# A change to a kernel

A Trainium2 kernel in raw Bass. Each change is traced through the code before it is run; then its result is given, and at the end why.

## The inputs

The reference program's inputs, by name, type and shape:

~~~text
L0_attn_hidden_states: float32 [1, 1024, 512]
L0_attn_wq: float32 [512, 512]
L0_attn_bq: float32 [512]
L0_attn_wk: float32 [512, 512]
L0_attn_bk: float32 [512]
L0_attn_wv: float32 [512, 512]
L0_attn_bv: float32 [512]
L0_attn_wl: float32 [512, 512]
L0_attn_bl: float32 [512]
L0_ffn_k0: bool [512, 512]
L0_ffn_s0: float32 []
L0_ffn_k1: bool [512, 512]
L0_ffn_s1: float32 []
L0_ffn_k2: bool [512, 512]
L0_ffn_s2: float32 []
L1_attn_Wq: float32 [512, 512]
L1_attn_Wk: float32 [512, 512]
L1_attn_Wv: float32 [512, 512]
L1_attn_Wo: float32 [512, 512]
L1_ffn_gate_w: float32 [16, 512]
L1_ffn_w_gate_up: float32 [16, 256, 512]
L1_ffn_w_down: float32 [16, 512, 128]
L1_ffn_shared_w_gate_up: float32 [1024, 512]
L1_ffn_shared_w_down: float32 [512, 512]
~~~

## The kernel

This version passes the check below. Parts that the changes do not touch are left out, as marked.

~~~python
from contextlib import ExitStack
import concourse.bass as bass
from concourse import mybir
F32 = mybir.dt.float32
F32R = mybir.dt.float32r
BF16 = mybir.dt.bfloat16
U8 = mybir.dt.uint8
U32 = mybir.dt.uint32
I32 = mybir.dt.int32
ALU = mybir.AluOpType
ACT = mybir.ActivationFunctionType
AX = mybir.AxisListType.X
P = 128
# ... lines 14 to 16 left out
G = 4
H = 32
HD = D // H
# ... lines 20 to 30 left out
CH = 16
NCH = P // CH
# ... lines 33 to 35 left out
ITEMS = ([("shared", 0, e) for e in range(SE)] + [("shared", 1, 0)] + [("block", b) for b in range(NB - 8)]
         + [("shared", 1, 1)] + [("block", b) for b in range(NB - 8, NB)] + [("shared", 1, e) for e in range(2, SE)])
LAST = ITEMS.index(("block", NB - 1))
class Ring:
# ... lines 40 to 49 left out
    def filled(self, engine, name):
        n = self.number[name]
        engine.wait_ge(self.full, n + 1)
        return self.banks[n % len(self.banks)]
    def take(self, engine, name):
        return self.filled(engine, name)
    def drained(self, engine, name):
        engine.wait_ge(self.free, self.number[name] + 1)
def build(nc, x, wq, wk, wv, bias, k0, k1, k2, s0, s1, s2, aq, ak, av, ao, gate, experts, shared,
          rope_c, factor_c, table_c, out, xs, ys):
    with ExitStack() as ctx:
# ... lines 61 to 64 left out
        banks = [ctx.enter_context(nc.psum_tensor(f"bank{i}", [P, 512], F32)) for i in range(8)]
# ... lines 66 to 69 left out
        XR = sb("XR", [P, 2 * DC * G * P], F32R)
        XT = XR[:, :].rearrange("p (a c n) -> p a c n", a=2, c=DC)
        with nc.sbuf_tensor("RPF", [P, 8192], F32) as RPF:
# ... lines 73 to 88 left out
        small = sb("small", [P, 4, CH], F32)
        hmax = sb("hmax", [P, H], F32)
        before = sb("before", [P, P], BF16)
# ... lines 92 to 97 left out
        with nc.sbuf_tensor("FP", [P, 18432], F32) as FP:
# ... lines 99 to 108 left out
        vT = FP[:, 14336:14336 + P * (HD + 1)].rearrange("p (s d) -> p s d", d=HD + 1)
        diagonals = WF[:, 6 * DC * D:8 * DC * D]
        kdiag = [t[:, a:a + 2048] for t, a in ((WF, 6 * DC * D), (WF, 7 * DC * D), (FP, 0), (FP, 2048), (RPF, 3264))]
        vdiag = [RPF[:, 1088 * n:1088 * n + 1088] for n in range(3)]
# ... lines 113 to 115 left out
        x1T = [XT, QS[:, 8320:12416].rearrange("p (a c n) -> p a c n", a=2, c=DC)]
# ... lines 117 to 139 left out
        coT = XT2[:, 1]
        places = [[slice(4 * P * (2 * n + b), 4 * P * (2 * n + b + 1)) for b in range(2)] for n in range(2)]
        relay_in = [[ys[rows, :].bitcast(F32R).rearrange("(d m) n -> d (m n)", m=4) for rows in of] for of in places]
        relay = [[ys[rows, :].rearrange("(x b m) n -> b x m n", b=4, m=4) for rows in of] for of in places]
        wblock = [FP[:, c:c + WCOLS] for c in (14336, 14336 + WCOLS, 0, WCOLS, 8704, 8704 + WCOLS)]
        xblock = FP[:, 3072:5120].rearrange("p (b n) -> p b n", b=XB_)
        xbT = FP[:, 5120:6144].rearrange("p (b c n) -> p b c n", b=2, c=DC)
        yblock = FP[:, 6144:7680].rearrange("p (b n) -> p b n", b=YB_)
        sg = FP[:, 7680:8704].rearrange("p (b n) -> p b n", b=2)
        gathered = FP[:, 8704:14336].rearrange("p (b n) -> p b n", b=YG)
        ac = FP[:, 17408:17920]
        diagonal = FP[:, WCOLS:WCOLS + TOP * G * P].rearrange("p (n q) -> p n q", q=P)
        ab = FP[:, 17920:18176].rearrange("p (b n) -> p b n", b=2)
        gates = FP[:, 17408:17472]
        table = FP[:, 17920:17920 + TABLE]
        rank, first, full, block_no = (table[:, a:b] for a, b in ((0, E), (E, E + E * E), (E + E * E, E + E * E + T),
                                                                 (E + E * E + T, TABLE)))
        lg, l2, tmp = (FP[:, 8704 + 128 * n:8832 + 128 * n].rearrange("p (t e) -> p t e", e=E) for n in range(3))
        oh, oslot = (FP[:, a:a + 256].rearrange("p (k t e) -> p k t e", k=TOP, e=E) for a in (9088, 9344))
        ranks = FP[:, 9600:9600 + (T + 1) * E].rearrange("p (t e) -> p t e", e=E)
        nblocks, base, ends = (FP[:, 9744 + E * n:9744 + E * (n + 1)] for n in range(3))
        over = FP[:, 9792:9920].rearrange("p (e k) -> p e k", k=T)
        firsts = FP[:, 9920:10176].rearrange("p (e f) -> p e f", f=E)
        passed = FP[0:1, 10176:10176 + NB * E].rearrange("p (b e) -> p b e", e=E)
        ownf = FP[0:1, 10688:10688 + NB]
        held = FP[:, 12288:14336].rearrange("p (j n) -> p j n", j=G)
        lgT = FP[0:E, 10816:10816 + T * P]
        slotf = FP[:, 10752:10768].rearrange("p (k t) -> p k t", k=TOP)
        tiny = FP[:, 18240:18280].rearrange("p (a t) -> p a t", t=T)
        XT3 = [RP[:, a:a + 4096].rearrange("p (a c n) -> p a c n", a=2, c=DC) for a in (4096, 0)]
        ah = XR[:, 0:2048].rearrange("p (b a n) -> p b a n", b=2, a=2)
        gr = XR[:, 2048:2048 + 2 * DC * E].rearrange("p (a c e) -> p a c e", a=2, c=DC)
        zeros = RP[:, 6144:8192].bitcast(F32)
        V = Ring(banks[0:2], sem("vbank_full"), sem("vbank_free"))
        A = Ring(banks[2:4], sem("abank_full"), sem("abank_free"))
        C = Ring(banks[4:6], sem("cbank_full"), sem("cbank_free"))
        S = Ring(banks[6:8], sem("sbank_full"), sem("sbank_free"))
        R = Ring(banks[6:8], sem("rbank_full"), sem("rbank_free"))
# ... lines 178 to 183 stand in the diff
        wa_in = [sem(f"wa_in{n}") for n in range(3)]
        k_in = [sem(f"k_in{n}") for n in range(3)]
        wc_in = [sem(f"wc_in{n}") for n in range(4)]
        shared_in = [sem(f"shared_in{n}") for n in range(2)]
        wblock_in = [sem(f"wblock_in{n}") for n in range(WB)]
        xblock_in = [sem(f"xblock_in{n}") for n in range(XB_)]
        yblock_out = [sem(f"yblock_out{n}") for n in range(YB_)]
        tile_gathered = [sem(f"tile_gathered{t}") for t in range(T)]
        zeros_ready = sem("zeros_ready")
        zeroed = sem("zeroed")
        picked_ready = sem("picked_ready")
        slots_ready = sem("slots_ready")
        owner_ready = sem("owner_ready")
        scattered = sem("scattered")
        xt_high = sem("xt_high")
        silu_done = sem("silu_done")
        diagonals_ready = sem("diagonals_ready")
        routed_added = sem("routed_added")
        combined = sem("combined")
        XBank = Ring(banks[0:1], sem("xtbank_full"), sem("xtbank_free"))
        YBank = Ring(banks[1:2], sem("ybank_full"), sem("ybank_free"))
        consts_in = sem("consts_in")
        bias_in = sem("bias_in")
        gate_in = sem("gate_in")
        out_done = sem("out_done")
        w_high = sem("w_high")
        w_split = sem("w_split")
        wo_split = sem("wo_split")
        k_ready = sem("k_ready")
        dve = sem("dve_step")
        act_step = sem("act_step")
        pool = sem("pool_step")
        small_ready = sem("small_ready")
        ident_ready = sem("ident_ready")
        masks_ready = sem("masks_ready")
        pads_ready = sem("pads_ready")
        x_ready = sem("x_ready")
        stats_ready = sem("stats_ready")
        offset_ready = sem("offset_ready")
# ... lines 223 to 238 left out
        vdiag_in = [sem(f"vdiag_in{n}") for n in range(3)]
# ... lines 240 to 255 left out
        def chunk(k):
            return divmod(k, NCH)
        def key_slot(k):
            return (k % 2, k // 2 + 1) if k < NCH + 2 else (2 + (k - NCH - 2) % 3, (k - NCH - 2) // 3 + 1)
        tiles_between = [(1, n, j) for n in range(3) for j in range(G)]
        tiles_of = [tiles_between[a:b] for a, b in ((2, 4), (4, 6), (6, 8), (8, 9), (9, 10), (10, 11), (11, 12))]
        def window(i):
# ... lines 263 to 265 left out
            if prev < cur:
                return slice(prev, cur + 1, cur - prev), P
            return slice(cur, prev + 1, prev - cur), 0
# ... lines 269 to 278 left out
        def _(pe):
# ... lines 280 to 290 left out
            def tokens(j):
                return [[XT[:, a, c, j * P:(j + 1) * P] for c in range(DC)] for a in range(2)]
            def every_fourth(j):
                return [[XT[:, a, c, j:G * P:G] for c in range(DC)] for a in range(2)]
# ... lines 295 to 298 left out
            def project(g, n, j, at=0, count=3 * DC):
                if at == 0:
                    pe.wait_ge(w_split, 1 + n)
                    V.drained(pe, ("x", g * G + (G - 1 if n == 2 else j)))
                    A.fill(pe, ("rows", g, n, j))
                b = A.banks[A.number["rows", g, n, j] % 2]
# ... lines 305 to 307 left out
                if at + count == 3 * DC:
                    mm.then_inc(A.full, 1)
            def to_heads(ring, g, n, *which):
                src = (qrow, krow, vrow)[n][g]
                A.drained(pe, ("rows", g, n, G - 1))
                for a in which:
                    b = ring.fill(pe, ("heads", g, n, a))
# ... lines 315 to 317 left out
            def scores(k):
                g, c = chunk(k)
# ... lines 320 to 328 left out
            def values(k):
                pe.wait_ge(vdiag_in[k % 3], 16 * 4 * (k // 3 + 1))
                pe.wait_ge(pt_ready, k + 1)
                b = S.fill(pe, ("values", k))
                n = 4 * (HD + 1)
                vals = vdiag[k % 3].rearrange("p (g s d) -> p g s d", g=4, s=CH)
# ... lines 335 to 338 left out
                mm.then_inc(S.full, 1)
            def contexts(g, *which):
                S.drained(pe, ("values", g * NCH + NCH - 1))
                for a in which:
                    b = V.fill(pe, ("context", g, a))
                    for m in range(4):
                        mm = nc.tensor.transpose(b[:, m * P:(m + 1) * P], cx[:, :, 4 * a + m], ident[:, :])
                    mm.then_inc(V.full, 1)
            def turn_x1(t):
                pe.wait_ge(x_ready, t + 1)
                transpose_row(("x1", t), X[:, t, :])
            def hidden(g, layer, *which):
                src = (x1T, h1)[layer][g]
                pe.wait_ge(k_ready, 1 if layer == 0 else 1 + DC)
                if layer == 0:
                    V.drained(pe, ("x1", g * G + G - 1))
                else:
                    pe.wait_ge(h_ready, (2 * g + 1) * DC)
                for o in which:
                    b = A.fill(pe, ("hidden", g, layer, o))
                    product(b[:, :], [(K[layer][:, c, o * P:(o + 1) * P], src[:, a, c, :]) for c in range(DC) for a in range(2)])\
                        .then_inc(A.full, 1)
            def last_layer(g, *which):
                pe.wait_ge(h_ready, (2 * g + 2) * DC)
                pe.wait_ge(k_ready, 1 + 2 * DC)
                ring = (V, A)[g]
                for j in which:
                    b = ring.fill(pe, ("ffn", g * G + j))
                    product(b[:, :], [(h2[g][:, a, c, j * P:(j + 1) * P], K[2][:, c, :]) for c in range(DC) for a in range(2)])\
                        .then_inc(ring.full, 1)
            pe.wait_ge(ident_ready, 2)
            pe.wait_ge(x_in[0], 16)
            for j in range(G):
                transpose_row(("x", j), X[:, j, :])
            for j in range(G):
                project(0, 0, j)
            for j in range(G):
                project(0, 1, j)
                to_heads(V, 0, 0, 2 * j, 2 * j + 1)
            for j in range(G):
                project(0, 2, j)
                to_heads(V, 0, 1, *range(3 * j, min(3 * j + 3, H // 4)))
            pe.wait_ge(x_in[1], 16)
            for j in range(0, G, 2):
                transpose_row(("x", G + j), X[:, G + j, :])
                transpose_row(("x", G + j + 1), X[:, G + j + 1, :])
                to_heads(S, 0, 2, j, j + 1)
                scores(j // 2)
            project(*tiles_between[0])
            project(*tiles_between[1])
            for k in range(2 * NCH):
                if k + 2 < 2 * NCH:
                    scores(k + 2)
                if k < 3:
                    project(*tiles_of[k][0])
                elif k < 5:
                    if k == 4:
                        pe.wait_ge(pads_ready, 3)
                    for part in range(2):
                        project(*tiles_of[k][0], 3 * part, 3)
                        to_heads(V, 1, k - 3, 2 * part, 2 * part + 1)
                elif k < 7:
                    project(*tiles_of[k][0])
                elif k == 7:
# ... lines 403 to 413 stand in the diff
                if k < 3:
                    project(*tiles_of[k][1])
                elif k < 5:
# ... lines 417 to 424 stand in the diff
                return slice(KS * hh, KS * hh + rows)
            def turn_x(t):
                pe.wait_ge(x_ready, T + t + 1)
                b = U.fill(pe, ("x2", t))
                for c in range(DC):
                    mm = nc.tensor.transpose(b[:, c * P:(c + 1) * P], X[:, t, c * P:(c + 1) * P], ident[:, :])
                mm.then_inc(U.full, 1)
            def part_of(ring, name, terms, at, count):
                b = ring.fill(pe, name) if at == 0 else ring.banks[ring.number[name] % len(ring.banks)]
                for n in range(at, at + count):
                    mm = nc.tensor.matmul(b[:, :], *terms[n], start=(n == 0), stop=(n == len(terms) - 1))
                if at + count == len(terms):
                    mm.then_inc(ring.full, 1)
            def project2(t, n, at=0, count=3 * DC):
                if at == 0:
                    U.drained(pe, ("x2", t))
                    if n == 2:
                        pe.wait_ge(w_split, 4)
                    else:
                        pe.wait_ge(kq_split, (8, 4)[n])
                part_of(R, ("qkv", t, n), split_terms(turned_parts(x2T[t]), chunks(wsplit((1, 2, 0).index(n)))), at, count)
            def turn_rotated(t, n):
                pe.wait_ge(rotated, 2 * t + 2 - n)
                b = U.fill(pe, ("turned", t, n))
                for c in range(DC):
                    mm = nc.tensor.transpose(b[:, c * P:(c + 1) * P], rowf[:, c * P:(c + 1) * P], ident[:, :])
                mm.then_inc(U.full, 1)
            def turn_maxima(t, f):
                pe.wait_ge(max_ready, 2 * t + f + 1)
                b = U.fill(pe, ("mx", t, f))
                nc.tensor.transpose(b[0:H, 0:P], mx.rearrange("p a l r -> p (a l r)"), ident[:, :]).then_inc(U.full, 1)
            def context_rows(ring, i, a):
                pe.wait_ge(ctx_ready, 2 * i + a + 1)
                b = ring.fill(pe, ("context2", i, a))
                for m in range(4):
                    mm = nc.tensor.transpose(b[:, m * P:(m + 1) * P], cT[:, (4 * a + m) * P:(4 * a + m + 1) * P], ident[:, :])
                mm.then_inc(ring.full, 1)
            def turn_context(rows, ring, i):
# ... lines 463 to 472 left out
            def row_scores(i, s):
# ... lines 474 to 476 left out
                slots, _ = window(i)
# ... lines 478 to 511 left out
            contexts(1, 0, 1)
            hidden(0, 1, 0)
            contexts(1, 2, 3)
# ... lines 515 to 519 left out
            turn_x1(G)
            turn_x1(G + 1)
            project2(0, 0)
            turn_x1(G + 2)
            turn_x1(G + 3)
# ... lines 525 to 539 left out
            for i in range(-1, T):
                t, r, d = i + 2, i + 1, i - 1
                for s in range(8):
# ... lines 543 to 566 left out
                    if (i, s) == (-1, 7):
                        A.drained(pe, ("ffn", T - 1))
# ... lines 569 to 616 left out
            def up(k):
                if ITEMS[k][0] == "shared":
                    _, g, e = ITEMS[k]
# ... lines 620 to 622 left out
                    for part in range(2):
                        bank = A.fill(pe, ("up", k, part))
                        w = [[m[:, c, part, :] for c in range(DC)] for m, _ in halves(e)]
                        product(bank[:, :], split_terms(w, x3)).then_inc(A.full, 1)
                else:
# ... lines 628 to 630 left out
                    bank = A.fill(pe, ("up", k, 0))
# ... lines 632 to 634 left out
                    mm.then_inc(A.full, 1)
            def down(k):
                if ITEMS[k][0] == "shared":
                    _, g, e = ITEMS[k]
# ... lines 639 to 641 left out
                    (_, dh), (_, dl) = halves(e)
# ... lines 643 to 648 left out
                else:
                    b = ITEMS[k][1]
                    A.drained(pe, ("up", k, 0))
# ... lines 652 to 682 left out
        def _(sp):
# ... lines 684 to 710 left out
            V.drained(sp, ("heads", 0, 1, H // 4 - 1))
            sp.wait_ge(diag_zero, 1)
            for k in range(2 * NCH):
                g, c = chunk(k)
                if 2 <= k < NCH + 2:
                    C.filled(sp, ("scores", k - 2))
                elif k >= NCH + 5:
                    C.filled(sp, ("scores", k - 3))
                if k == NCH:
                    V.drained(sp, ("heads", 1, 1, H // 4 - 1))
                if k == NCH + 2:
                    sp.wait_ge(diag_zero, 3)
                if k == NCH + 4:
                    sp.wait_ge(diag_zero, 4)
                slot, _ = key_slot(k)
                for j in range(G):
                    rows = slice(32 * j, 32 * j + HD)
                    sp.dma_start(kdiag[slot][rows, 512 * j:512 * j + 512].rearrange("p (g n) -> p g n", g=4),
                                 kT[rows].rearrange("p (g a) h -> p g (a h)", g=4)[:, :, P * c:P * c + P]).then_inc(kdiag_in[slot], 16)
                if k == NCH + 4:
                    load_kernel(1, k1)
            load_kernel(2, k2)
            C.filled(sp, ("scores", 2 * NCH - 1))
# ... lines 734 to 753 left out
            for t in range(T):
                relay_rows(t, 1)
                relay_rows(t, 0)
                if t == 1:
                    A.filled(sp, ("hidden", 1, 1, DC - 1))
# ... lines 759 to 785 left out
        def _(v):
# ... lines 787 to 793 left out
            def tile_parts(j):
                return [XT[:, a, :, j * P:(j + 1) * P] for a in range(2)]
            def every_fourth(j):
                return [XT[:, a, :, j:G * P:G] for a in range(2)]
# ... lines 798 to 803 left out
            def low_xt(name, parts, ring=V):
                b = ring.take(v, name)[:, :].rearrange("p (c n) -> p c n", c=DC)
                hi, lo = parts
                highs[0] += 1
                v.wait_ge(xt_high, highs[0])
                tt(lo, b, hi.bitcast(F32), ALU.subtract).then_inc(ring.free, 1)
# ... lines 810 to 815 left out
            def low_piece(m):
                n, q = 1, slice(m % 4 * D, m % 4 * D + D)
# ... lines 818 to 825 left out
            def rows_biased(g, n, j):
                v.wait_ge(bias_in, 16)
                b = A.filled(v, ("rows", g, n, j))
# ... lines 829 to 833 left out
                tt(dst, b[:, :].rearrange(turned, d=HD), bias_n.rearrange(turned, d=HD), ALU.add).then_inc(A.free, 1)
# ... lines 835 to 840 left out
            def shift(k):
# ... lines 842 to 845 left out
                tt(sc[k % 2], b, small[:, 0, :].rearrange("p (s a) -> p s a", a=1).broadcast_to([P, CH, H]), ALU.subtract)\
                    .then_inc(C.free, 1)
            def turn_weights(k):
                v.wait_ge(expd, k + 1)
                if k >= 2:
                    S.drained(v, ("values", k - 2))
                nc.vector.transpose(pT[:, k % 2], sc[k % 2]).then_inc(pt_ready, 1)
            def contexts(k):
                _, c = chunk(k)
                b = S.take(v, ("values", k))[:, 0:CH * (HD + 1)].rearrange("p (a g d) -> p a g d", a=4, g=4)
                r = small[:, 2 + k % 2, :].rearrange("p (a g d) -> p a g d", a=4, g=4)
                own(nc.vector.reciprocal(r, b[:, :, :, HD:HD + 1]))
                tt(cx.rearrange("p (g a) d -> p a g d", g=4)[:, 4 * c:4 * c + 4], b[:, :, :, 0:HD],
                   r.broadcast_to([P, 4, 4, HD]), ALU.mult).then_inc(S.free, 1)
# ... lines 860 to 864 left out
            def first_stats(g, *which):
                V.drained(v, ("context", g, HD // 4 - 1))
                for j in which:
                    ins = stats(g * G + j)
                    if j < G - 1:
                        ins.then_inc(dve, 1)
                        steps[0] += 1
                    else:
                        ins.then_inc(stats_ready, 1)
            def hidden_low(g, layer, *which):
                dst = (h1, h2)[layer][g]
                for o in which:
                    A.drained(v, ("hidden", g, layer, o))
                    tt(dst[:, 1, o, :], hf[g][:, o % 2, :], dst[:, 0, o, :].bitcast(F32), ALU.subtract).then_inc(h_ready, 1)
            def ffn_out(g, *which):
                ring = (V, A)[g]
# ... lines 881 to 892 left out
            def rates(tiles, batch):
                v.wait_ge(std_ready, batch + 1)
                own(nc.vector.reciprocal(rstd[:, tiles], std[:, tiles]))
                nc.vector.scalar_tensor_tensor(offset[:, tiles], mv[:, tiles, 0], -1.0, rstd[:, tiles], ALU.mult, ALU.mult)\
                    .then_inc(offset_ready, 1)
            for j in range(G):
                low_xt(("x", j), every_fourth(j))
# ... lines 900 to 906 left out
            rows_biased(0, 0, 3)
            v.wait_ge(consts_in, CONSTS)
            nc.vector.memset(minus[:, DC:DC + 1], -1.0).then_inc(small_ready, 1)
            nc.vector.tensor_scalar(minus[:, 0:DC], factor[:, 1, :], -1.0, None, ALU.mult).then_inc(small_ready, 1)
            for j in range(G):
                rows_biased(0, 1, j)
            for j in range(G):
                rows_biased(0, 2, j)
            def values_out(ring, g, a):
                b = ring.take(v, ("heads", g, 2, a))
                nc.vector.tensor_copy(vT[:, :, 4 * a:4 * a + 4].rearrange("p s h -> p h s"),
                                      b[:, :].rearrange("p (h s) -> p h s", h=4)).then_inc(ring.free, 1)
            V.drained(v, ("heads", 0, 1, H // 4 - 1))
            for j in range(G):
                low_xt(("x", G + j), every_fourth(j))
                if j == 1:
                    for a in range(HD // 4):
                        values_out(S, 0, a)
                    shift(0)
            rows_biased(*tiles_between[0])
            for k in range(2 * NCH):
                if k + 1 < 2 * NCH:
                    shift(k + 1)
                if k == 0:
                    rows_biased(*tiles_between[1])
                turn_weights(k)
                if k == 3:
                    v.wait_ge(zeroed, 16 * ((NB + 3) // 4))
                if k < 3:
                    rows_biased(*tiles_of[k][0])
                if k == 7:
                    v.wait_ge(vdiag_in[(NCH - 1) % 3], 16 * 4 * ((NCH - 1) // 3 + 1))
                    values_out(A, 1, 1)
                    values_out(A, 1, 3)
                if k >= 1:
                    contexts(k - 1)
                if k < 7:
                    rows_biased(*tiles_of[k][-1])
# ... lines 945 to 958 stand in the diff
                name = ("qkv", t, n)
                b = R.take(v, name)[:, :].rearrange("p (h d) -> p h d", d=HD)
                o = rh.rearrange("p (h d) -> p h d", d=HD)
                r = rt.rearrange("p (h d) -> p h d", d=HD)
                cos, sin = (rope[:, t, a:a + 1, :].broadcast_to([P, H, HD]) for a in range(2))
                k = HD // 2
                if (t, n) != (0, 1):
                    v.wait_ge(rotated, 2 * t + 1 - n)
                tt(r, b, cos, ALU.mult).then_inc(turned_halves, 1)
                tt(o[:, :, 0:k], b[:, :, k:HD], sin[:, :, 0:k], ALU.mult).then_inc(turned_halves, 1)
                if n == 1 and 1 <= t <= 3:
                    R.drained(v, ("qkv", t - 1, 2))
                tt(o[:, :, k:HD], b[:, :, 0:k], sin[:, :, k:HD], ALU.mult).then_inc(R.free, 1)
            def rope_sum(t, n):
                R.drained(v, ("qkv", t, n))
                if n == 0:
                    U.filled(v, ("turned", t, 1))
                elif t >= 1:
                    U.filled(v, ("turned", t - 1, 0))
                tt(rowf.rearrange("p (c x m) -> p c m x", c=4, m=4), rh.rearrange("p (c m x) -> p c m x", c=4, m=4),
                   rt.rearrange("p (c m x) -> p c m x", c=4, m=4), ALU.add).then_inc(rotated, 1)
            def parts_low(t, n):
                b = U.take(v, ("turned", t, n))
                v.wait_ge(parts_high, 2 * t + 2 - n)
                tt(parts(t, n)[:, 1, :], b[:, :], parts(t, n)[:, 0, :].bitcast(F32), ALU.subtract).then_inc(U.free, 1)
            def low_dense(name, lo, hi):
                b = U.take(v, name)[:, :].rearrange("p (c n) -> p c n", c=DC)
                highs[0] += 1
                v.wait_ge(xt_high, highs[0])
                tt(lo, b, hi.bitcast(F32), ALU.subtract).then_inc(U.free, 1)
            def context_divided(ring, i, a):
                b = ring.take(v, ("context2", i, a))[:, :].rearrange("p (h r) -> p h r", r=32)
                r = hsum[:, a, :].rearrange("p (h r) -> p h r", r=1)
                own(nc.vector.reciprocal(r, b[:, :, HD:HD + 1]))
                turned = co.rearrange("p (c m e d) -> p m c e d", c=4, m=4, e=2)
                for m in range(2):
                    g = slice(8 * m, 8 * m + 8)
# ... lines 996 to 1013 left out
            def row_maxima(i, s):
                n = P if i == 0 else 2 * P
                _, m0 = window(i)
# ... lines 1017 to 1038 left out
            def low_x1(*tiles):
                for t in tiles:
                    low_xt(("x1", t), [x1T[1][:, a, :, t % G * P:(t % G + 1) * P] for a in range(2)])
# ... lines 1042 to 1045 left out
            for o in range(DC):
                hidden_low(0, 1, o)
                first_stats(1, o)
            rates(slice(G, T), 1)
            ffn_out(0, 0)
            rates(slice(0, 1), 2)
# ... lines 1052 to 1054 left out
            rates(slice(1, G), 3)
# ... lines 1056 to 1078 left out
            for i in range(-1, T):
                t, r, d = i + 2, i + 1, i - 1
                for s in range(8):
# ... lines 1082 to 1106 left out
                    if (i, s) == (-1, 6):
                        rates(slice(G, T), 4)
# ... lines 1109 to 1119 left out
            rates(slice(0, T - 1), 5)
            low_dense(("co", T - 1), ca[1], ca[0])
            def low_x3(*tiles):
                for t in tiles:
                    low_xt(("x3", t), [XT3[t // G][:, a, :, t % G * P:(t % G + 1) * P] for a in range(2)], x3_ring(t))
# ... lines 1125 to 1135 left out
            rates(slice(T - 1, T), 6)
# ... lines 1137 to 1189 left out
            for k, item in enumerate(ITEMS):
                if item == ("shared", 0, SE - 2):
                    shared_low(SE - 1)
                if k + 1 < len(ITEMS) and ITEMS[k + 1][0] == "block":
                    b = ITEMS[k + 1][1]
                    bank = XBank.take(v, ("xblock", b))[:, :].rearrange("p (c n) -> p c n", c=DC)
                    if b >= 2:
                        A.filled(v, ("up", item_of[b - 2], 0))
                    nc.vector.tensor_copy(xbT[:, b % 2], bank).then_inc(XBank.free, 1)
                v.wait_ge(silu_done, k + 1)
                if item[0] == "shared":
                    bank = A.filled(v, ("up", k, 1))
# ... lines 1202 to 1204 left out
                    tt(ac, sg[:, k % 2, :], bank[:, :], ALU.mult).then_inc(A.free, 2)
                    A.drained(v, ("up", k, 1))
# ... lines 1207 to 1210 left out
                else:
                    bank = A.filled(v, ("up", k, 0))
                    v.wait_ge(down_done, k - 1)
                    tt(ab[:, k % 2, :], sg[:, k % 2, 0:P], bank[:, P:2 * P], ALU.mult).then_inc(A.free, 1)
# ... lines 1215 to 1231 left out
                elif k == len(ITEMS) - 1:
                    combine(3)
            def last_stats(tiles, batch):
# ... lines 1235 to 1241 left out
                q = slice(tiles[0], tiles[-1] + 1)
                own(nc.vector.reciprocal(rstd[:, q], std[:, q]))
                nc.vector.scalar_tensor_tensor(offset[:, q], mv[:, q, 0], -1.0, rstd[:, q], ALU.mult, ALU.mult).then_inc(offset_ready, 1)
# ... lines 1245 to 1252 left out
        def _(s):
# ... lines 1254 to 1259 left out
            def high_piece(m):
                n, q = (0, 2, 1)[m // 4], slice(m % 4 * D, m % 4 * D + D)
                s.wait_ge(wc_in[n], 16 if n == 1 else 16 * DC)
                act(W[:, 2 * n, q], raw_c[n][:, q], ACT.Copy).then_inc(w_high, 1)
            def roots(tiles, batch):
                s.wait_ge(stats_ready, batch + 1)
                act(std[:, tiles], mv[:, tiles, 1], ACT.Sqrt, bias=epst[:, 0:1]).then_inc(std_ready, 1)
            def normalise(t):
                act(X[:, t, :], X[:, t, :], ACT.Identity, scale=rstd[:, t:t + 1], bias=offset[:, t:t + 1]).then_inc(x_ready, 1)
            def high_xt(name, hi, ring=V):
                b = ring.filled(s, name)[:, :].rearrange("p (c n) -> p c n", c=DC)
                act(hi, b, ACT.Copy).then_inc(xt_high, 1)
            def high_x(t):
                high_xt(("x", t), XT[:, 0, :, t % G:G * P:G])
# ... lines 1274 to 1278 left out
            def heads_out(ring, g, n, *which):
                dst = (qT[g], kT, vT)[n]
                for a in which:
                    b = ring.take(s, ("heads", g, n, a))
                    act(dst[:, :, 4 * a:4 * a + 4].rearrange("p s h -> p h s"), b[:, :].rearrange("p (h s) -> p h s", h=4),
                        ACT.Copy).then_inc(ring.free, 1)
            def exponentials(k):
                C.drained(s, ("scores", k))
                act(sc[k % 2], sc[k % 2], ACT.Exp, scale=SCALE).then_inc(expd, 1)
            def conn_weights(n, c=0):
                s.wait_ge(k_in[n], 16)
                if n == 0:
                    act(K[0][:, :, :], kraw[:, :, :], ACT.Identity, scale=2.0, bias=minus[:, DC:DC + 1]).then_inc(k_ready, 1)
                else:
                    act(K[n][:, c, :], kraw[:, c, :], ACT.Identity, scale=factor[:, 0, c:c + 1], bias=minus[:, c:c + 1])\
                        .then_inc(k_ready, 1)
            def load_piece(m):
                n, c = (0, 2)[m // 4], m % 4
                nc.scalar.dma_start(raw_c[n][:, c * D:(c + 1) * D], (ak, aq)[m // 4][c * P:(c + 1) * P, :]).then_inc(wc_in[n], 16)
            s.wait_ge(w_split, 3)
            V.drained(s, ("x", G - 1))
            heads_out(V, 0, 0, *range(H // 4))
            heads_out(V, 0, 1, *range(H // 4))
            for j in range(G):
                high_x(G + j)
            exponentials(0)
            def hidden_out(g, layer, *which):
                dst = (h1, h2)[layer][g]
                for o in which:
                    n = (2 * g + layer) * DC + o
                    b = A.take(s, ("hidden", g, layer, o))
                    if n >= 2:
                        s.wait_ge(h_ready, n - 1)
                    act(dst[:, 0, o, :], b[:, :], ACT.Relu, scale=scales[:, layer:layer + 1]).then_inc(act_step, 1)
                    act(hf[g][:, o % 2, :], b[:, :], ACT.Relu, scale=scales[:, layer:layer + 1]).then_inc(A.free, 1)
            for k in range(NCH - 1):
                exponentials(k + 1)
                if k == 3:
                    V.drained(s, ("x", T - 1))
                    heads_out(V, 1, 0, *range(H // 4))
                elif k == 4:
                    s.wait_ge(kdiag_in[1], 16 * G * (NCH // 2))
                    heads_out(V, 1, 1, *range(H // 4))
# ... lines 1322 to 1350 stand in the diff
                    high_piece(2 * k - 26)
                    high_piece(2 * k - 25)
            hidden_out(0, 0, *range(DC))
            def parts_out_high(t, n):
                b = U.filled(s, ("turned", t, n))
                if t >= 1:
                    s.wait_ge(parts_out[n], 48 * t)
                act(parts(t, n)[:, 0, :], b[:, :], ACT.Copy).then_inc(parts_high, 1)
            def values_out(t, before):
                R.drained(s, before)
                b = R.take(s, ("qkv", t, 2))
                act(vaug[:, t % 4, :, 0:HD], b[:, :].rearrange("p (h d) -> p h d", d=HD), ACT.Copy).then_inc(R.free, 1)
            def high_dense(name, hi):
                b = U.filled(s, name)[:, :].rearrange("p (c n) -> p c n", c=DC)
                act(hi, b, ACT.Copy).then_inc(xt_high, 1)
            def context_out(i, a):
                s.wait_ge(weighed, 8 * i + 4 * a + 4)
                if i >= 1:
                    U.filled(s, ("context2", i - 1, a))
                act(cT[:, a * 512:(a + 1) * 512], weighing[:, :], ACT.Copy).then_inc(ctx_ready, 1)
            def weights_out(i, hg, w):
                for a in range(2):
                    n = 8 * i + hg + a
                    if w == 0 and n >= 4:
                        s.wait_ge(weighed, n - 3)
                    b = Q.take(s, ("keyscores", i, hg + a, w))
                    act(PT[(hg + a) % 4][:, w], b[:, :].rearrange("p (m q) -> p m q", m=4), ACT.Exp, scale=SCALE).then_inc(Q.free, 1)
            def shared_high(e):
                s.wait_ge(shared_in[e % 2], 16 * (e // 2 + 1))
                act(W[:, 2 * e, 0:WCOLS], wblock[e % 2], ACT.Copy).then_inc(we_high, 1)
            for o in range(DC):
                hidden_out(0, 1, o)
                high_piece(4 + o)
            roots(slice(G, T), 1)
            s.wait_ge(offset_ready, 2)
            for t in range(G, T):
                normalise(t)
            roots(slice(0, 1), 2)
            s.wait_ge(offset_ready, 3)
            normalise(0)
            high_dense(("x2", 0), x2T[0][:, 0])
            roots(slice(1, G), 3)
            for t in (G, G + 1):
                high_xt(("x1", t), x1T[1][:, 0, :, t % G * P:(t % G + 1) * P])
            s.wait_ge(offset_ready, 4)
            normalise(1)
            for t in (G + 2, G + 3):
                high_xt(("x1", t), x1T[1][:, 0, :, t % G * P:(t % G + 1) * P])
# ... lines 1399 to 1409 left out
            for t in (2, 3):
                normalise(t)
# ... lines 1412 to 1416 left out
            for i in range(-1, T):
                t, d = i + 2, i - 1
                for step in range(8):
# ... lines 1420 to 1434 left out
                    if (i, step) == (-1, 6):
                        roots(slice(G, T), 4)
                        s.wait_ge(offset_ready, 5)
                        for t4 in range(G, T):
                            normalise(t4)
# ... lines 1440 to 1450 left out
            def high_x3(t):
                high_xt(("x3", t), XT3[t // G][:, 0, :, t % G * P:(t % G + 1) * P], x3_ring(t))
            roots(slice(0, T - 1), 5)
            high_dense(("co", T - 1), coT[:, 0])
            s.wait_ge(offset_ready, 6)
            normalise(0)
            for t in range(1, T - 1):
                normalise(t)
            high_x3(0)
            high_x3(1)
            roots(slice(T - 1, T), 6)
            s.wait_ge(offset_ready, 7)
            normalise(T - 1)
# ... lines 1464 to 1477 left out
            for k, item in enumerate(ITEMS):
                if k == LAST + 1:
                    block_out(LAST)
                bank = A.filled(s, ("up", k, 0))
                n = D if item[0] == "shared" else P
                if k >= 2:
                    A.drained(s, last_fill(k - 2))
# ... lines 1485 to 1491 left out
            for n, (a, b) in enumerate(((0, G), (G, G + 2), (G + 2, T))):
                roots(slice(a, b), 7 + n)
                s.wait_ge(offset_ready, n + 8)
                for t in range(a, b):
                    act(X[:, t, :], X[:, t, :], ACT.Identity, scale=rstd[:, t:t + 1], bias=offset[:, t:t + 1]).then_inc(x_out, 1)
        @block.gpsimd
        def _(p):
            nc.gpsimd.memset(ident[:, :], 0.0).then_inc(ident_ready, 1)
            p.wait_ge(ident_ready, 1)
            nc.gpsimd.affine_select(out=ident[:, :], in_=ident[:, :], compare_op=ALU.not_equal, fill=1.0, base=0,
                                    pattern=[[-1, P]], channel_multiplier=1).then_inc(ident_ready, 1)
            nc.gpsimd.memset(qrow[0][:, :, :, HD:2 * HD], 0.0).then_inc(pads_ready, 1)
            nc.gpsimd.memset(zeros, 0.0).then_inc(zeros_ready, 1)
            nc.gpsimd.memset(krow[0][:, :, :, HD:2 * HD], 0.0).then_inc(pads_ready, 1)
            nc.gpsimd.memset(diagonals, 0.0).then_inc(diag_zero, 1)
            nc.gpsimd.memset(maskb[:, :], 0.0).then_inc(masks_ready, 1)
            nc.gpsimd.memset(identb[:, :], 0.0).then_inc(masks_ready, 1)
            p.wait_ge(masks_ready, 2)
            nc.gpsimd.affine_select(out=identb[:, :], in_=identb[:, :], compare_op=ALU.not_equal, fill=1.0, base=0,
                                    pattern=[[-1, P]], channel_multiplier=1).then_inc(masks_ready, 1)
            for k, (base, step) in enumerate(((0, -1), (-1, 1), (0, -1))):
                m = maskb[:, k * P:(k + 1) * P]
                nc.gpsimd.affine_select(out=m, in_=m, compare_op=ALU.is_ge, fill=-BIG, base=base,
                                        pattern=[[step, P]], channel_multiplier=-step).then_inc(masks_ready, 1)
            nc.gpsimd.memset(onesb[:, :], 1.0).then_inc(pool, 1)
            p.wait_ge(pool, 1)
            nc.gpsimd.affine_select(out=before[:, :], in_=onesb[:, :], compare_op=ALU.is_ge, fill=0.0, base=-1,
                                    pattern=[[1, P]], channel_multiplier=-1).then_inc(pool, 1)
            p.wait_ge(w_split, 3)
            nc.gpsimd.memset(vT[:, :, HD:HD + 1], 1.0).then_inc(pool, 1)
            V.filled(p, ("heads", 0, 1, H // 4 - 1))
            nc.gpsimd.memset(RPF[:, 0:3 * 1088], 0.0).then_inc(diag_zero, 1)
            S.drained(p, ("heads", 0, 2, HD // 4 - 1))
            p.wait_ge(pool, 3)
            p.wait_ge(diag_zero, 2)
            def low_piece(m):
                n, q = (0, 2)[m // 4], slice(m % 4 * D, m % 4 * D + D)
                p.wait_ge(w_high, 3 + m + 1)
# ... lines 1530 to 1544 stand in the diff
                if k == 6:
                    V.filled(p, ("heads", 1, 0, H // 4 - 1))
                    nc.gpsimd.memset(FP[:, 0:4096], 0.0).then_inc(diag_zero, 1)
                if k == 7:
                    A.drained(p, ("rows", 1, 2, G - 1))
                    nc.gpsimd.memset(RPF[:, 3264:5312], 0.0).then_inc(diag_zero, 1)
            for m in range(8):
                low_piece(m)
            p.wait_ge(zeroed, 16 * ((NB + 3) // 4))
            A.filled(p, ("hidden", 0, 1, DC - 1))
            nc.gpsimd.memset(vaug[:, :, :, HD:HD + 1], 1.0).then_inc(ones_ready, 1)
            for n in range(2):
                nc.gpsimd.memset(kS[0:P // 4, n].bitcast(F32), (-1.0, 0.0)[n]).then_inc(edge_ready, 1)
            def stack_rows(t, n):
                p.wait_ge(parts_out[n], 48 * (t + 1))
                if t >= 3:
                    Q.filled(p, ("keyscores", t - 3, 7, 1 if t >= 4 else 0))
                if t == 0:
                    p.wait_ge(edge_in, 64)
                dst = (qS[t % 3], kS[:, t % 4])[n]
                nc.gpsimd.dma_start(dst.rearrange("d a q -> d (a q)"), relay_in[n][t % 2]).then_inc(stack_in[n][t % 2], 16)
            def stack_maxima(t, f):
                U.drained(p, ("mx", t, f))
                for a in range(2):
                    nc.gpsimd.dma_start(qS[t % 3][KS * a + 3:KS * a + 8:4, 8 * f:8 * f + 8, :],
                                        mxT[HD * a:HD * a + HD, f, :]).then_inc(max_in[f], 16)
            def mask(i, hg, w):
                for a in range(2):
                    Q.drained(p, ("keyscores", i, hg + a, w))
                    pt = PT[(hg + a) % 4][:, w]
                    if w == 0:
                        ins = nc.gpsimd.affine_select(out=pt, in_=pt, compare_op=ALU.is_ge, fill=0.0, base=0,
                                                      pattern=[[0, 4], [1, P]], channel_multiplier=-1)
                    else:
                        ins = nc.gpsimd.affine_select(out=pt, in_=pt, compare_op=ALU.is_ge, fill=0.0, base=-1,
                                                      pattern=[[0, 4], [-1, P]], channel_multiplier=1)
                    ins.then_inc(pt_masked if w == 1 or i == 0 else pool, 1)
            stack_rows(0, 1)
# ... lines 1583 to 1585 left out
            A.filled(p, ("ffn", T - 1))
# ... lines 1587 to 1608 left out
            for b in range(NB):
                if b >= XB_:
                    XBank.filled(p, ("xblock", b - XB_))
# ... lines 1612 to 1663 left out
        args.append(nc.dram_tensor(name, (NB * P, D), _mybir.dt.from_np(np.dtype("float32")), kind="Internal").ap())
# ... lines 1665 to 1667 left out
~~~

## The check

Each version is built for the chip and then run in the instruction-level simulator with its race detector on. The run must end, and the outputs must be finite and agree with the reference within bounds. A version can fail by a data race, a semaphore race, a deadlock, NaN or inf, wrong values, a read of memory that it has not written, or a refusal by the build. The simulator fills memory that was never written with NaN and refuses most reads of bytes that still belong to an earlier tile.

## Change 1, to the kernel above

~~~diff
--- before.py
+++ after.py
@@ -178,6 +178,10 @@
         Q = Ring(banks[2:4], sem("qbank_full"), sem("qbank_free"))
         U = Ring(banks[4:5], sem("ubank_full"), sem("ubank_free"))
         weighing = banks[5]
+        def value_diagonal(queue, k, g):
+            c = chunk(k)[1]
+            queue.dma_start(vdiag[k % 3][32 * g:32 * g + 32, 272 * g:272 * g + 272].rearrange("p (s d) -> p s d", s=CH),
+                            vT[32 * g:32 * g + 32, CH * c:CH * c + CH, :]).then_inc(vdiag_in[k % 3], 16)
         def x3_ring(t):
             return (V, Q)[t % 2]
         x_in = [sem(f"x_in{g}") for g in range(2)]
@@ -403,11 +407,11 @@
                     for a in range(0, HD // 4, 2):
                         to_heads(V, 1, 2, a)
                         to_heads(A, 1, 2, a + 1)
-                if k == 11:
-                    turn_x1(0)
-                    turn_x1(1)
+                if k == NCH:
+                    contexts(0, *range(HD // 4))
                 elif k in (12, 13):
-                    turn_x1(k - 10)
+                    turn_x1(2 * k - 24)
+                    turn_x1(2 * k - 23)
                 elif k >= 14:
                     hidden(0, 0, 2 * k - 28, 2 * k - 27)
                 values(k)
@@ -417,8 +421,6 @@
                     for part in range(2, 4):
                         project(*tiles_of[k][0], 3 * part, 3)
                         to_heads(V, 1, k - 3, 2 * part, 2 * part + 1)
-                if k == NCH:
-                    contexts(0, *range(HD // 4))
             def head(z):
                 return 8 * (z // 2 % 4) + 2 * (z // 8) + z % 2
             def half(hh, rows):
@@ -945,14 +947,13 @@
                 if k == NCH:
                     V.drained(v, ("heads", 1, 2, 2))
                     add_contexts(0, *range(HD // 4))
-                    first_stats(0, *range(G))
-                if k == NCH + 1:
+                elif k in (NCH + 1, NCH + 2):
+                    first_stats(0, 2 * (k - NCH) - 2, 2 * (k - NCH) - 1)
+                elif k == 11:
                     rates(slice(0, G), 0)
-                if k == 11:
-                    low_xt(("x1", 0), tile_parts(0))
-                    low_xt(("x1", 1), tile_parts(1))
                 elif k in (12, 13):
-                    low_xt(("x1", k - 10), tile_parts(k - 10))
+                    for t in (2 * k - 24, 2 * k - 23):
+                        low_xt(("x1", t), tile_parts(t))
             hidden_low(0, 0, 0, 1)
             contexts(2 * NCH - 1)
             def rotate(t, n):
@@ -1322,29 +1323,33 @@
             exponentials(NCH)
             s.wait_ge(vdiag_in[(NCH - 1) % 3], 16 * 4 * ((NCH - 1) // 3 + 1))
             heads_out(V, 1, 2, 0, 2)
+            A.drained(s, ("heads", 1, 2, HD // 4 - 1))
+            S.filled(s, ("values", NCH - 3))
+            for g in range(2, 4):
+                value_diagonal(nc.scalar, NCH, g)
             exponentials(NCH + 1)
             C.filled(s, ("scores", NCH + 1))
             conn_weights(0)
             A.drained(s, ("heads", 1, 2, HD // 4 - 1))
             load_piece(0)
             load_piece(1)
-            roots(slice(0, G), 0)
             exponentials(NCH + 2)
             load_piece(2)
             load_piece(3)
-            s.wait_ge(offset_ready, 1)
-            for t in range(G):
-                normalise(t)
             for k in range(11, 2 * NCH):
+                if k == 12:
+                    roots(slice(0, G), 0)
                 exponentials(k)
                 if k <= 12:
                     load_piece(2 * k - 18)
                     load_piece(2 * k - 17)
-                if k == 11:
-                    for t in range(2):
+                if k in (12, 13):
+                    if k == 12:
+                        s.wait_ge(offset_ready, 1)
+                    for t in (2 * k - 24, 2 * k - 23):
+                        normalise(t)
+                    for t in (2 * k - 24, 2 * k - 23):
                         high_xt(("x1", t), XT[:, 0, :, t * P:(t + 1) * P])
-                elif k <= 13:
-                    high_xt(("x1", k - 10), XT[:, 0, :, (k - 10) * P:(k - 9) * P])
                 if k <= 14:
                     conn_weights(1, k - 11)
                 if k in (13, 14):
@@ -1530,15 +1535,13 @@
                 nc.gpsimd.tensor_tensor(W[:, 2 * n + 1, q], raw_c[n][:, q], W[:, 2 * n, q].bitcast(F32), ALU.subtract)\
                     .then_inc(kq_split, 1)
             for k in range(2 * NCH):
-                _, c = chunk(k)
                 if k >= 3:
                     S.filled(p, ("values", k - 3))
                 if k == NCH:
                     V.drained(p, ("heads", 1, 2, HD // 4 - 2))
                     A.drained(p, ("heads", 1, 2, HD // 4 - 1))
-                for g in range(4):
-                    nc.gpsimd.dma_start(vdiag[k % 3][32 * g:32 * g + 32, 272 * g:272 * g + 272].rearrange("p (s d) -> p s d", s=CH),
-                                        vT[32 * g:32 * g + 32, CH * c:CH * c + CH, :]).then_inc(vdiag_in[k % 3], 16)
+                for g in range(2 if k == NCH else 4):
+                    value_diagonal(nc.gpsimd, k, g)
                 if k == 2:
                     A.drained(p, ("rows", 1, 0, G - 1))
                     nc.gpsimd.memset(krow[1][:, :, :, HD:2 * HD], 0.0).then_inc(pads_ready, 1)
~~~

### Trace

**Step 1. Hunks in order.**
1. A helper `value_diagonal(queue, k, g)` issues one DMA from `vT` into `vdiag[k % 3]`, incrementing `vdiag_in[k % 3]` by 16.
2. On PE, `contexts(0, ...)` moves within trip k = 8 from after `values(8)` to before it. `turn_x1` moves from k = 11, 12, 13 to pairs at 12 and 13.
3. The old `contexts(0, ...)` place is removed.
4. On the vector engine, `first_stats` spreads over k = 9 and 10, `rates` moves to 11, and `low_xt` runs in pairs at 12 and 13.
5. On the scalar engine, two waits and two DMAs (k = 8, g = 2, 3) go in after `heads_out(V, 1, 2, 0, 2)`. `roots`, `normalise` and `high_xt` move to k = 12 and 13.
6. On gpsimd, trip 8 issues only g = 0, 1.

**Step 2. The helper.** With P = 128 and CH = 16, NCH is 8. For k = 8, `chunk(8)[1]` is 0 and the slot is 8 % 3 = 2. The access patterns equal the removed ones, and an SBUF-to-SBUF DMA from the scalar queue without cast is legal. Trip 8 issues g = 2, 3 on scalar and g = 0, 1 on gpsimd, so all four quarters are written once.

**Step 3. Can PE at k = 8 now deadlock?** `contexts(0, ...)` first does `S.drained(pe, ("values", 7))`. The vector engine drains it in its trip 8 through `contexts(7)`, after `shift(9)` and `turn_weights(8)`. `scores(9)` was issued in PE trip 7. `turn_weights(8)` needs `expd` 9, which is the scalar `exponentials(NCH)`, and that needs only `shift(8)` from vector trip 7. None of these needs `values(8)`.

The four V fills alternate between two banks, so the third waits for the first to be drained. `add_contexts(0, ...)` stands behind `V.drained(v, ("heads", 1, 2, 2))`, supplied by scalar `heads_out`, which comes before the new scalar waits. Its body is left out, but it precedes any vector wait on `values(8)`, whose `contexts(8)` comes in trip 9. No cycle is seen.

**Step 4. Statistics and normalisation order.** `first_stats(0, 0, 1)` runs at vector k = 9 and `(2, 3)` at k = 10, where j = 3 increments `stats_ready`. `rates` at k = 11 waits for `std_ready` 1. Scalar `roots` sits at the start of trip 12, after `exponentials(11)`, which the vector engine's `turn_weights(11)` needs. At that time the vector engine has already done `shift(12)`, so scalar `exponentials(12)` follows freely. Then `offset_ready` 1 comes from vector trip 11. This order runs through.

**Step 5. The x1 pairs.** At k = 12: 2·12−24 = 0 and 2·12−23 = 1. At k = 13: tiles 2 and 3. PE `turn_x1(0)` waits for `x_ready` 1 from `normalise(0)` in scalar trip 12. The vector engine's `low_xt` at 12 frees the two V banks, so tiles 2 and 3 fill at k = 13. `hidden(0, 0, 0, 1)` at k = 14 waits for x1 tile 3. The order of names on V and of `xt_high` counts stays 0, 1, 2, 3, so both agree.

**Step 6. New scalar DMAs, the destination.** Could they overwrite `vdiag[2]` while `values(5)` reads it? `S.filled(s, ("values", NCH - 3))` waits for values 5, the slot's last reader. The zeroing of `RPF` and the first fills of the slot lie before values 5 through `vdiag_in[2]` at 128. This side is closed.

**Step 7. Semaphore `vdiag_in[2]`.** Before k = 8 it holds 2·64 = 128, all landed before values 5. Two queues now add 32 each, and PE waits for 16·4·3 = 192, which needs all four. The next increments, at gpsimd k = 11, stand behind `S.filled(p, ("values", 8))`. No other increments can meet the wait.

**Step 8. New scalar DMAs, the source.** Is `vT` complete when they read it? The source is `vT[32 * g:32 * g + 32, 0:16, :]` for g = 2, 3, all d. The columns come from four writers:
- heads 1 and 3 (d 4:8 and 12:16): vector `values_out(A, 1, 1)` and `values_out(A, 1, 3)`, covered by `A.drained(s, ("heads", 1, 2, HD // 4 - 1))`;
- heads 0 and 2 (d 0:4 and 8:12): scalar `heads_out(V, 1, 2, 0, 2)`, whose `act(...)` ends in `.then_inc(ring.free, 1)` on `vbank_free`.

The scalar engine goes from that `act` to the A wait, the S wait and the `dma_start`. No line waits for `vbank_free` between them. The gpsimd path, in contrast, has `V.drained(p, ("heads", 1, 2, HD // 4 - 2))` for just this.

**Step 9. Does scalar program order close it?** The Trainium skill's PSUM page states that the sequencer waits for earlier instructions only to be dispatched to the engine, not to be complete. Its DMA page adds that semaphore waits happen on the issuing sequencer before the DMA is dispatched, and that the transfer then runs on the SDMA engines. So the DMA may read `vT` while the ACTIVATE for head 2, or even head 0, is still writing it. The element ranges overlap: the activation writes every s, including 0:16, on every partition.

**Step 10. Does one of the two waits order it indirectly?** `abank_free` at heads 3 is raised by vector copies in vector trip 7. They wait for `vdiag_in[1]` and the A bank fills. PE fills V heads 0, A heads 1, V heads 2, A heads 3; the V fill of head 2 waits for the bank used two fills earlier, (1, 1, 2) or (1, 1, 3), not for head 0 or 2 of n = 2. `values(5)` was issued before those transposes. Neither wait carries the completion of the scalar writes of heads 0 and 2, so the suspicion of step 8 stands.

**Step 11. Other neighbours.** The scalar `load_piece` and `conn_weights` calls keep their order; `roots` and `normalise` simply come later. Gpsimd trip 8 keeps both drained waits, so its own two quarters are ordered. No space grows.

**Step 12. Weighing.** The moves of statistics and transposes hold. The fault met first is expected to be the unordered pair: scalar writes of `vT` heads 0 and 2 against the scalar-queue DMA reads for k = 8, g = 2 and 3. It is absent from the waits on every schedule, so the race detector should report it. Wrong values would be only a consequence. The forecast is a data race.

Verdict before the run: it fails with a data race (chance of passing: 7 in 100).

### Result

The version failed with a data race.

~~~text
RaceCondition: Single-core race (core 0)
READ(FP) without proper synchronization with prior op WRITE(FP) which is Activation instruction #53, but this READ is only synchronized with Activation instructions through #51. The current op is SDMA packets on HWDGE queue of Activation (qActDynamicHW) engines 0,1,2,3,4,5,6,7,8,9,10,11,12,13,14,15 (#0 on engine 0).
Prior Instruction I-7665 : ACT Activation wait:S[vbank_full]>=41 out=[dt.float32@FP_set+14336:[[18432, 128], [1, 4], [17, 128]]] in=[dt.float32@bank0_set:[[512, 128], [1, 512]], 0, 1, 0] func=ActivationFunctionType.Copy  update:S[vbank_free]++1
Current Instruction I-7670 : ACT DMACopy wait:S[sbank_full]>=10 out=[dt.float32@RPF_set+527008:[[8192, 32], [1, 272]]] in=[dt.float32@FP_set+1193984:[[18432, 32], [1, 272]]] queue=qActDynamicHW mode=Copy oob_is_err=True cce_op=AluOpType.bypass single_packet=False ant_dge_precooked=False  update:S[vdiag_in2]+=16
~~~

## Trying a fix

Steps 8 to 10 found it: `I-7665`, Activation #53, is `heads_out` for head 0, writing `FP` from 14336; `I-7670` is the g = 2 DMA reading the same columns, ordered only through #51. The repair must supply the missing `vbank_free` wait, counting head 2 too.

~~~diff
--- before.py
+++ after.py
@@ -1325,4 +1325,5 @@
             heads_out(V, 1, 2, 0, 2)
             A.drained(s, ("heads", 1, 2, HD // 4 - 1))
+            V.drained(s, ("heads", 1, 2, HD // 4 - 2))
             S.filled(s, ("values", NCH - 3))
             for g in range(2, 4):
~~~

The wait counts the V drain of head 2, and head 0 is drained before it by the same engine, so both writes are complete before either DMA is issued. The supplier stands earlier on the scalar engine, so no cycle arises. Later `vbank_free` increments come from the vector engine after its own wait for the same count. The remaining risk is a second fault among the moved statistics and transposes, hidden so far; their traced order holds. Chance of passing: 88 in 100.

The patched version stopped with an error in the simulator.

~~~text
RuntimeError: Attempt to update semaphore #209 vdiag_in2 but it's being used by a software dma
~~~

### A second try, on top of the first

The data race is no longer reported; another fault that it hid now stops the run. Semaphore #209, `vdiag_in2`, is in use by a software DMA when something else updates it. In trip `NCH` = 8 the slot is 8 % 3 = 2: gpsimd issues g = 0, 1 as software DMAs, and the change's `value_diagonal(nc.scalar, NCH, g)` issues g = 2, 3 as hardware DMAs with the same `.then_inc(vdiag_in[k % 3], 16)`. Step 7 summed only the counts. A repair has to give the scalar pair its own semaphore. PE must then wait for 32 there at k = 8, and for 2 · 16 less on `vdiag_in[2]` at k = 8, 11 and 14: 160, 224 and 288. The slot 0 and 1 counts stay. Issuing all four quarters from gpsimd instead would undo the split.

~~~diff
--- before.py
+++ after.py
@@ -179,8 +179,8 @@
         U = Ring(banks[4:5], sem("ubank_full"), sem("ubank_free"))
         weighing = banks[5]
-        def value_diagonal(queue, k, g):
+        def value_diagonal(queue, k, g, done):
             c = chunk(k)[1]
             queue.dma_start(vdiag[k % 3][32 * g:32 * g + 32, 272 * g:272 * g + 272].rearrange("p (s d) -> p s d", s=CH),
-                            vT[32 * g:32 * g + 32, CH * c:CH * c + CH, :]).then_inc(vdiag_in[k % 3], 16)
+                            vT[32 * g:32 * g + 32, CH * c:CH * c + CH, :]).then_inc(done, 16)
         def x3_ring(t):
             return (V, Q)[t % 2]
@@ -242,4 +242,5 @@
         kq_split = sem("kq_split")
         vdiag_in = [sem(f"vdiag_in{n}") for n in range(3)]
+        vdiag_act = sem("vdiag_act")
         ones_ready = sem("ones_ready")
         max_ready = sem("max_ready")
@@ -332,5 +333,8 @@
                 mm.then_inc(C.full, 1)
             def values(k):
-                pe.wait_ge(vdiag_in[k % 3], 16 * 4 * (k // 3 + 1))
+                split = k >= NCH and k % 3 == NCH % 3
+                pe.wait_ge(vdiag_in[k % 3], 16 * (4 * (k // 3 + 1) - (2 if split else 0)))
+                if k == NCH:
+                    pe.wait_ge(vdiag_act, 16 * 2)
                 pe.wait_ge(pt_ready, k + 1)
                 b = S.fill(pe, ("values", k))
@@ -1328,5 +1332,5 @@
             S.filled(s, ("values", NCH - 3))
             for g in range(2, 4):
-                value_diagonal(nc.scalar, NCH, g)
+                value_diagonal(nc.scalar, NCH, g, vdiag_act)
             exponentials(NCH + 1)
             C.filled(s, ("scores", NCH + 1))
@@ -1543,5 +1547,5 @@
                     A.drained(p, ("heads", 1, 2, HD // 4 - 1))
                 for g in range(2 if k == NCH else 4):
-                    value_diagonal(nc.gpsimd, k, g)
+                    value_diagonal(nc.gpsimd, k, g, vdiag_in[k % 3])
                 if k == 2:
                     A.drained(p, ("rows", 1, 0, G - 1))
~~~

Each semaphore is now raised by one kind of DMA, and PE at k = 8 waits for both pairs of quarters. The later fills of slot 2 stand behind `S.filled` for values 8, so they come after both waits. The printed waits on `vdiag_in[1]` are untouched. Risks are a left-out wait that counts `vdiag_in[2]` in full, one more semaphore in a kernel that already has many, and a fault later in the moved code. None of them is visible in the printed lines. Chance of passing: 82 in 100.

The patched version passed the check.

The run confirms that with `V.drained` on the scalar engine and the separate semaphore `vdiag_act` the check passes; the patched version was not run on a chip. The patch cures both faults and keeps the split: scalar still issues g = 2, 3. It costs one more semaphore and a second PE wait at k = 8. The wait change at k = 8, 11 and 14 was not run alone. No printed line waits for `vdiag_in[2]` with the old counts.

## Why change 1 failed

The first rule is on skill pages: the sequencer waits for earlier engine instructions to be dispatched, not completed, and DMAs run on separate engines. Before the change gpsimd issued all four quarters behind `V.drained(p, ("heads", 1, 2, HD // 4 - 2))` and the A wait. By that rule a chip could copy stale `vT` values too; not run.

The second rule is the simulator's: its message refuses an update of a semaphore that is in use by a software DMA. The message does not name the updater; in the printed lines the only one besides gpsimd's own software DMAs is the scalar queue's pair of hardware DMAs. The runs do not show what a chip would do with the shared semaphore. Before the change only gpsimd's DMAs raised `vdiag_in[2]` in the printed lines.

The trace in hindsight. The forecast of a data race was right. Step 8 decided it, with steps 9 and 10, but a second fault stood behind it.

Step 7 checked the count of `vdiag_in[2]` and closed the matter. Step 2 had named the two queues, and neither asked whether a software DMA and a hardware DMA may raise one semaphore. The run of the first try showed that the simulator refuses it. That try had placed the remaining risk among the moved statistics and transposes; the fault lay in the semaphore of the new DMAs.

Step 10's "(1, 1, 2) or (1, 1, 3)" is false: H // 4 = 8, so head 2's V fill comes two after `("heads", 1, 1, 7)`. The conclusion holds.

Step 8's "four writers" omits a fifth: gpsimd's memset sets column HD to 1.0.

Step 4's "has already done `shift(12)`" is not guaranteed: `roots` waits for `stats_ready` from vector trip 10, and `shift(12)` is in trip 11. It is harmless, since `exponentials(12)` waits for that drain itself.

Step 3 rested partly on the left-out body of `add_contexts`. The patched version keeps those reorderings and passed, which settles the deadlock doubts of steps 3 to 5 for the simulator.

To carry over. When a DMA moves to the queue of an engine whose own compute instruction writes the DMA's source, check for a wait that can pass only once that instruction has completed, directly or through another engine, or for an explicit drain of that engine between the two; program order there is not enough. Check also which kind of DMA already raises its completion semaphore: a right total does not make the simulator accept one shared by a software and a hardware queue.
